# A change to a kernel

A Trainium2 kernel in Tile for eight cores. Each change is traced through the code before it is run; then its result is given, and at the end why.

## The inputs

From the reference program:

~~~python
kernel_name = 'mk_decoder_preln_d1_seqx_r4_6c532a'
~~~

The reference program's inputs, by name, type and shape, before any split over the cores:

~~~text
x: bfloat16 [16, 128, 512]
ctx_2048: bfloat16 [16, 128, 512]
L0_attn_w_qkv: bfloat16 [512, 1536]
L0_attn_w_proj: bfloat16 [512, 512]
L0_xattn_w: bfloat16 [512]
L0_xattn_u: bfloat16 [512]
L0_ffn_Wg: bfloat16 [8, 512]
L0_ffn_W1: bfloat16 [8, 352, 512]
L0_ffn_W2: bfloat16 [8, 352, 512]
L0_ffn_W3: bfloat16 [8, 512, 352]
~~~

## The kernel

This version passes the check below. Lines that stand in the diff are not repeated here, as marked.

~~~python
import functools
import ml_dtypes
import numpy as np
from concourse import bass, mybir
from concourse.libnrt import (
    TRN2_NUM_CORES_PER_NODE,
    PhysicalAddress,
    get_dma_mask_from_physical,
    logical_to_physical_core_id,
)
F32 = mybir.dt.float32
BF = mybir.dt.bfloat16
ALU = mybir.AluOpType
ACTF = mybir.ActivationFunctionType
AX = mybir.AxisListType
NODE = TRN2_NUM_CORES_PER_NODE
CORES = ("core_a", "core_b", "hbm")
MT = (128, 128, 96)
NEG = -1e30
LIM = 41.0
def input_shard_spec():
    return {
        "x": (CORES, None, None),
        "ctx_2048": (CORES, None, None),
        "L0_ffn_W1": (CORES, None, None),
        "L0_ffn_W2": (CORES, None, None),
        "L0_ffn_W3": (CORES, None, None),
    }
@functools.cache
def route(node_id_4):
    phys_of = [logical_to_physical_core_id(lg, node_id_4, trn_type="TRN2") for lg in range(NODE)]
    progs = {}
    for lg, ps in enumerate(phys_of):
        pd = phys_of[lg - lg % 8]
        progs[ps] = (lg % 8, pd, get_dma_mask_from_physical(ps, pd))
    return tuple(progs[p] for p in range(NODE))
def constants():
    p = np.arange(128)
    ident = np.eye(128, dtype=np.float32)
# ... lines 40 to 48 stand in the diff
    rotT[ev, ev + 1] = 1.0
    freqs = (1.0 / 10000.0 ** (np.arange(0, 32, 2, dtype=np.float32) / np.float32(32))).astype(np.float32)
# ... lines 51 to 73 stand in the diff
        w1n = wn[:, 0:1536].rearrange("p (t d) -> p t d", t=3)
# ... lines 75 to 351 stand in the diff
                        pa = PhysicalAddress.from_phys(dst)
                        cc.remote_dma(recv[b][:, rank, :], o[:], remote_sem=cc.sems[b], pid=pa.pnc, routing_id=pa.rid, dma_engine_mask=mask)
                    else:
                        total = sum(bin(m).count("1") for (k, d, m) in r if k and d == arm.pa.phys)
                        if b == 0:
                            cc.wait_entry_barrier(synchronizes=[x[:] for x in recv])
# ... lines 358 to 366 stand in the diff
~~~

## The check

Each version is built for the chip and then run in the instruction-level simulator with its race detector on. The run must end, and the outputs must be finite and agree with the reference within bounds. A version can fail by a data race, a semaphore race, a deadlock, NaN or inf, wrong values, a read of memory that it has not written, or a refusal by the build. The simulator fills memory that was never written with NaN and refuses most reads of bytes that still belong to an earlier tile. Tile gives a tile its slot at its first write; tiles of one tag take their slots in the order in which the code first writes them, while other ready work may be reordered; a deadlock over slots is found when the kernel is built.

## Change 1, to the kernel above

~~~diff
--- before.py
+++ after.py
@@ -40,9 +40,6 @@
     sel = np.zeros((128, 4, 128), np.float32)
     for t in range(4):
         sel[p % 32 == t, t, :] = 1.0
-    sel8 = np.zeros((128, 8, 128), np.float32)
-    for e in range(8):
-        sel8[e, e, :] = 1.0
     rotT = np.zeros((128, 128), np.float32)
     ev = p[::2]
     rotT[ev + 1, ev] = -1.0
@@ -51,23 +48,41 @@
     f = np.outer(np.arange(128, dtype=np.float32), freqs).astype(np.float32)
     pair = (p % 32) // 2
     cos = np.cos(f)[:, pair].T
-    cf = np.sin(f)[:, pair].T.astype(np.float32)
-    cb = np.concatenate([ident, sel.reshape(128, -1), sel8.reshape(128, -1), rotT, cos], 1)
-    return cb.astype(ml_dtypes.bfloat16), cf
+    sin = np.sin(f)[:, pair].T
+    cb = np.concatenate([ident, rotT, cos, sin, sel.reshape(128, -1)], 1).astype(ml_dtypes.bfloat16)
+    cr = np.zeros((2, 1408), np.float32)
+    for i, (a, big) in enumerate(((-1.0, 1e30), (1.0, 1e30), (1.0, -1e30))):
+        cr[0, i * 128 : i * 128 + 128] = a
+        cr[1, i * 128] = big
+    cr[1, 384:] = 1.0
+    return cb, cr.astype(ml_dtypes.bfloat16)
+class Streams:
+    def __init__(self, *streams):
+        self.heap = [[t0, i, g] for i, (t0, g) in enumerate(streams)]
+    def run(self, until):
+        while self.heap and not until():
+            it = min(self.heap, key=lambda h: (h[0], h[1]))
+            try:
+                it[0] += next(it[2])
+            except StopIteration:
+                self.heap.remove(it)
 def kernel(tc, ins, outs):
     nc = tc.nc
     out = outs[0]
-    cb_np, cf_np = constants()
-    cb_d = nc.inline_tensor(cb_np, name="const_bf")
-    cf_d = nc.inline_tensor(cf_np, name="const_f")
+    cb_np, cr_np = constants()
+    cb_d = nc.inline_tensor(cb_np, name="const_b")
+    cr_d = nc.inline_tensor(cr_np, name="const_r")
+    E = mybir.EngineType
     with (
         tc.tile_pool(name="sb", bufs=1) as sb,
         tc.tile_pool(name="ps", bufs=1, space=bass.MemoryType.PSUM) as ps,
+        tc.manual_schedule(engines={E.PE, E.Activation, E.DVE, E.Pool}),
     ):
+        BUFS = {"g": 4, "x": 3, "y": 1}
         xt = [sb.tile([128, 512], BF, name=f"x{b}") for b in range(2)]
         ct = [sb.tile([128, 512], BF, name=f"c{b}") for b in range(2)]
-        cb = sb.tile([128, 1920], BF, name="cb")
-        cf = sb.tile([128, 128], F32, name="cf")
+        cb = sb.tile([128, 1024], BF, name="cb")
+        cr = sb.tile([2, 1408], BF, name="cr")
         wqkv = sb.tile([128, 4, 1536], BF, tag="wqkv", name="wqkv")
         wp = sb.tile([128, 4, 512], BF, name="wp")
         wn = sb.tile([128, 4480], BF, tag="wn", name="wn")
@@ -75,277 +90,380 @@
         w2n = wn[:, 1536:3072].rearrange("p (t d) -> p t d", t=3)
         w3n = wn[:, 3072:4480].rearrange("p (k h) -> p k h", k=4)
         wgn = sb.tile([8, 512], BF, name="wgn")
-        wu = sb.tile([128, 2, 4], BF, name="wu")
         wqkv_d = ins["L0_attn_w_qkv"].rearrange("(k p) n -> p k n", p=128)
+        nc.scalar.dma_start(cb[:, 0:512], cb_d[:, 0:512])
         nc.sync.dma_start(xt[0][:], ins["x"][0])
-        nc.scalar.dma_start(cb[:], cb_d[:])
-        for i in range(2):
+        for i in range(3):
             nc.sync.dma_start(wqkv[:, :, i * 512 : (i + 1) * 512], wqkv_d[:, :, i * 512 : (i + 1) * 512])
-        for wn, nm, q in ((w1n, "L0_ffn_W1", nc.sync), (w2n, "L0_ffn_W2", nc.scalar)):
+        nc.scalar.dma_start(cr[:, 0:384], cr_d[:, 0:384])
+        nc.scalar.dma_start(cr[1:2, 384:1408], cr_d[1:2, 384:1408])
+        nc.gpsimd.dma_start(cr[0:1, 384:896], ins["L0_xattn_w"][None, :])
+        nc.gpsimd.dma_start(cr[0:1, 896:1408], ins["L0_xattn_u"][None, :])
+        for wv, nm in ((w1n, "L0_ffn_W1"), (w2n, "L0_ffn_W2")):
             d = ins[nm][0]
-            q.dma_start(wn[:, 0:2, :], d[0:256, :].rearrange("(t p) d -> p t d", p=128))
-            q.dma_start(wn[0:96, 2, :], d[256:352, :])
-        nc.scalar.dma_start(w3n, ins["L0_ffn_W3"][0].rearrange("(k p) h -> p k h", p=128))
-        nc.scalar.dma_start(cf[:], cf_d[:])
-        nc.sync.dma_start(wqkv[:, :, 1024:1536], wqkv_d[:, :, 1024:1536])
+            nc.sync.dma_start(wv[:, 0:2, :], d[0:256, :].rearrange("(t p) d -> p t d", p=128))
+            nc.sync.dma_start(wv[0:96, 2, :], d[256:352, :])
+        nc.sync.dma_start(w3n, ins["L0_ffn_W3"][0].rearrange("(k p) h -> p k h", p=128))
         nc.sync.dma_start(xt[1][:], ins["x"][1])
-        nc.scalar.dma_start(ct[0][:], ins["ctx_2048"][0])
+        nc.sync.dma_start(cb[:, 512:1024], cb_d[:, 512:1024])
         nc.sync.dma_start(wp[:], ins["L0_attn_w_proj"].rearrange("(k p) n -> p k n", p=128))
-        nc.scalar.dma_start(wgn[:], ins["L0_ffn_Wg"][:, :])
-        with nc.allow_non_contiguous_dma("small"):
-            nc.gpsimd.dma_start(wu[:, 0, :], ins["L0_xattn_w"].rearrange("(c p) -> p c", p=128))
-            nc.gpsimd.dma_start(wu[:, 1, :], ins["L0_xattn_u"].rearrange("(c p) -> p c", p=128))
-        nc.scalar.dma_start(ct[1][:], ins["ctx_2048"][1])
+        nc.sync.dma_start(ct[0][:], ins["ctx_2048"][0])
+        nc.sync.dma_start(ct[1][:], ins["ctx_2048"][1])
+        nc.sync.dma_start(wgn[:], ins["L0_ffn_Wg"][:, :])
         ident = cb[:, 0:128]
-        rotT = cb[:, 1664:1792]
-        cosT = cb[:, 1792:1920]
-        sinT = cf[:, 0:128]
+        rotT = cb[:, 128:256]
+        cosT = cb[:, 256:384]
+        sinT = cb[:, 384:512]
+        nc.scalar.preload_act_table_set("natural_log_exp_and_others")
+        va = [sb.tile([128, 16, 33], BF, name=f"va{b}") for b in range(2)]
+        nm = [sb.tile([128, 4, 32], BF, name=f"nm{b}") for b in range(2)]
+        mm = [sb.tile([128, 513], F32, name=f"m{b}") for b in range(2)]
+        pp = [sb.tile([128, 513], BF, name=f"p{b}") for b in range(2)]
+        qq = [sb.tile([128, 513], BF, name=f"q{b}") for b in range(2)]
+        wloc = [sb.tile([128, 8 * M + 512], BF, name=f"wloc{t}") for t, M in enumerate(MT)]
+        wall = [sb.tile([128, 8, 8 * M + 512], BF, name=f"wall{t}") for t, M in enumerate(MT)]
+        eps = sb.tile([128, 1], F32, name="eps")
         neghalf = sb.tile([128, 1], F32, name="neghalf")
+        nc.gpsimd.memset(eps[:], 1e-5)
         nc.gpsimd.memset(neghalf[:], -0.5)
-        def bank(tag, dt=F32):
-            t = ps.tile([128, 512], dt, tag=tag, bufs={"gu": 4, "x": 3, "y": 1}[tag], name=f"ps_{tag}")
-            return t
-        def transpose4(src, rows=128, cols=128, tag="x"):
-            t = ps.tile([128, 4, 128], BF, tag=tag, bufs={"gu": 4, "x": 3}[tag], name=f"pt_{tag}")
+        for b in range(2):
+            nc.gpsimd.memset(va[b][:, :, 32:33], 1.0)
+            nc.gpsimd.memset(nm[b][:], 0.0)
+            for t in (mm, pp, qq):
+                nc.gpsimd.memset(t[b][:, 0:1], 0.0)
+        nc.gpsimd.memset(wloc[2][:, 8 * 96 :], 0.0)
+        def bank(tag, dt=F32, shape=(128, 512)):
+            return ps.tile(list(shape), dt, tag=tag, bufs=BUFS[tag], name=f"ps_{tag}")
+        def transpose4(src, tag, rows=128, cols=128):
+            t = bank(tag, BF, (128, 4, 128))
             for k in range(4):
                 nc.tensor.transpose(t[0:cols, k, 0:rows], src(k), ident[0:rows, 0:rows])
             return t
-        def layernorm(src, dst, nm):
-            st = sb.tile([128, 6], F32, name=f"st{nm}")
-            mv = sb.tile([128, 2], F32, name=f"mv{nm}")
-            ve = sb.tile([128, 1], F32, name=f"ve{nm}")
-            rs = sb.tile([128, 1], F32, name=f"rs{nm}")
+        def layernorm(src, dst, name):
+            st = sb.tile([128, 6], F32, name=f"st{name}")
+            mv = sb.tile([128, 2], F32, name=f"mv{name}")
+            rs = sb.tile([128, 1], F32, name=f"rs{name}")
             nc.vector.bn_stats(st[:], src)
+            yield 0.75
             nc.vector.bn_aggr(mv[:], st[:])
-            nc.vector.tensor_scalar(ve[:], mv[:, 1:2], 1e-5, None, ALU.add)
-            nc.gpsimd.tensor_tensor(rs[:], ve[:], neghalf[:], ALU.pow)
+            yield 0.2
+            if name in ("a0", "a1", "k0"):
+                nc.scalar.activation(rs[:], mv[:, 1:2], ACTF.Ln, bias=eps[:])
+                nc.scalar.activation(rs[:], rs[:], ACTF.Exp, scale=-0.5)
+            else:
+                nc.gpsimd.tensor_tensor(rs[:], mv[:, 1:2], eps[:], ALU.add)
+                nc.gpsimd.tensor_tensor(rs[:], rs[:], neghalf[:], ALU.pow)
+            yield 0.5
             nc.vector.tensor_scalar(dst, src, mv[:, 0:1], rs[:], ALU.subtract, ALU.mult)
-        def attn_front(b):
+            yield 0.6
+        R = {}
+        def attention(b):
+            px, pw = ("g", "x") if b == 0 else ("x", "y")
             xn = sb.tile([128, 512], BF, tag=f"xn{b}", name=f"xn{b}")
-            layernorm(xt[b][:], xn[:], f"a{b}")
-            tp = transpose4(lambda k: xn[:, k * 128 : (k + 1) * 128])
+            yield from layernorm(xt[b][:], xn[:], f"a{b}")
+            tp = transpose4(lambda k: xn[:, k * 128 : (k + 1) * 128], pw)
             xT = sb.tile([128, 4, 128], BF, name=f"xT{b}")
             nc.scalar.copy(xT[:], tp[:])
-            return xT
-        def qk_side(b, xT, base, nm):
-            pa = bank("gu")
-            pb = bank("gu")
-            for t in range(4):
-                c0 = base + t * 128
-                for k in range(4):
-                    nc.tensor.matmul(pa[:, t * 128 : (t + 1) * 128], lhsT=wqkv[:, k, c0 : c0 + 128], rhs=xT[:, k, :], start=k == 0, stop=k == 3)
-            qb = sb.tile([128, 4, 128], BF, name=f"qb{nm}{b}")
-            nc.scalar.copy(qb[:].rearrange("p t n -> p (t n)"), pa[:])
-            nc.tensor.matmul(pb[:], lhsT=rotT, rhs=qb[:].rearrange("p t n -> p (t n)"), start=True, stop=True)
-            m1 = sb.tile([128, 4, 128], BF, name=f"m1{nm}{b}")
-            m2 = sb.tile([128, 4, 128], BF, name=f"m2{nm}{b}")
-            r = sb.tile([128, 4, 128], BF, name=f"r{nm}{b}")
-            pb3 = pb[:].rearrange("p (t n) -> p t n", t=4)
-            nc.vector.tensor_tensor(m1[:], qb[:], cosT[:, None, :].broadcast_to([128, 4, 128]), ALU.mult)
-            nc.vector.tensor_tensor(m2[:], pb3, sinT[:, None, :].broadcast_to([128, 4, 128]), ALU.mult)
-            nc.vector.tensor_tensor(r[:], m1[:], m2[:], ALU.add)
-            return r
-        def attention(b, xT):
-            qT = qk_side(b, xT, 0, "q")
-            kT = qk_side(b, xT, 512, "k")
-            pv = bank("x")
+            yield 1.2
+            qb, rt, m1 = {}, {}, {}
+            for i, n in enumerate("qk"):
+                pa = bank(px)
+                for t in range(4):
+                    c0 = i * 512 + t * 128
+                    for k in range(4):
+                        nc.tensor.matmul(pa[:, t * 128 : (t + 1) * 128], lhsT=wqkv[:, k, c0 : c0 + 128], rhs=xT[:, k, :], start=k == 0, stop=k == 3)
+                yield 1.1
+                qb[n] = sb.tile([128, 4, 128], BF, name=f"qb{n}{b}")
+                nc.scalar.copy(qb[n][:].rearrange("p t n -> p (t n)"), pa[:])
+                yield 0.1
+            for n in "qk":
+                pb = bank(px)
+                nc.tensor.matmul(pb[:], lhsT=rotT, rhs=qb[n][:].rearrange("p t n -> p (t n)"), start=True, stop=True)
+                m1 = sb.tile([128, 4, 128], BF, name=f"m1{n}{b}")
+                m2 = sb.tile([128, 4, 128], BF, name=f"m2{n}{b}")
+                rt[n] = sb.tile([128, 4, 128], BF, name=f"r{n}{b}")
+                nc.vector.tensor_tensor(m1[:], qb[n][:], cosT[:, None, :].broadcast_to([128, 4, 128]), ALU.mult)
+                yield 0.4
+                nc.vector.tensor_tensor(m2[:], pb[:].rearrange("p (t n) -> p t n", t=4), sinT[:, None, :].broadcast_to([128, 4, 128]), ALU.mult)
+                yield 0.7
+                nc.vector.tensor_tensor(rt[n][:], m1[:], m2[:], ALU.add)
+                yield 0.4
+            qT, kT = rt["q"], rt["k"]
+            pv = bank(pw)
             for k in range(4):
                 nc.tensor.matmul(pv[:], lhsT=xT[:, k, :], rhs=wqkv[:, k, 1024:1536], start=k == 0, stop=k == 3)
-            va = sb.tile([128, 16, 33], BF, name=f"va{b}")
-            nc.gpsimd.memset(va[:, :, 32:33], 1.0)
-            nc.scalar.copy(va[:, :, 0:32], pv[:].rearrange("p (h d) -> p h d", h=16))
-            S = [bank("gu") for _ in range(4)]
+            nc.scalar.copy(va[b][:, :, 0:32], pv[:].rearrange("p (h d) -> p h d", h=16))
+            S = [bank("g") for _ in range(4)]
             for t in range(4):
                 for j in range(4):
                     r = slice(32 * j, 32 * j + 32)
                     nc.tensor.matmul(S[j][:, t * 128 : (t + 1) * 128], lhsT=qT[r, t, :], rhs=kT[r, t, :], start=True, stop=True)
-            nm = sb.tile([128, 4, 32], BF, name=f"nm{b}")
-            nc.gpsimd.memset(nm[:], 0.0)
+            yield 0.8
             for j in range(4):
-                nc.vector.tensor_reduce(nm[:, j, 0:4], S[j][:].rearrange("p (t n) -> p t n", t=4), axis=AX.X, op=ALU.max, negate=True)
-            ptn = ps.tile([128, 128], BF, tag="x", bufs=3, name="ptn")
-            nc.tensor.transpose(ptn[:], nm[:].rearrange("p a b -> p (a b)"), ident)
+                nc.vector.tensor_reduce(nm[b][:, j, 0:4], S[j][:].rearrange("p (t n) -> p t n", t=4), axis=AX.X, op=ALU.max, negate=True)
+                yield 0.6
+            ptn = bank(pw, BF, (128, 128))
+            nc.tensor.transpose(ptn[:], nm[b][:].rearrange("p a b -> p (a b)"), ident)
             nmT = sb.tile([128, 128], BF, name=f"nmT{b}")
             nc.vector.tensor_copy(nmT[:], ptn[:])
             P = sb.tile([128, 4, 4, 128], BF, tag="P", name=f"P{b}")
-            ST = [bank("gu") for _ in range(4)]
+            ST = [bank("g") for _ in range(4)]
             for t in range(4):
                 for j in range(4):
                     r = slice(32 * j, 32 * j + 32)
-                    o = ST[j][:, t * 128 : (t + 1) * 128]
-                    nc.tensor.matmul(o, lhsT=kT[r, t, :], rhs=qT[r, t, :], start=True, stop=False)
-                    nc.tensor.matmul(o, lhsT=cb[r, 128 + t * 128 : 256 + t * 128], rhs=nmT[r, :], start=False, stop=True)
+                    nc.tensor.matmul(ST[j][:, t * 128 : (t + 1) * 128], lhsT=kT[r, t, :], rhs=qT[r, t, :], start=t == 0, stop=False)
+            yield 0.5
+            for t in range(4):
+                for j in range(4):
+                    r = slice(32 * j, 32 * j + 32)
+                    nc.tensor.matmul(ST[j][:, t * 128 : (t + 1) * 128], lhsT=cb[r, 512 + t * 128 : 640 + t * 128], rhs=nmT[r, :], start=False, stop=t == 3)
+            yield 0.7
             for j in range(4):
                 nc.scalar.activation(P[:, j].rearrange("p a b -> p (a b)"), ST[j][:], ACTF.Exp, scale=float(1.0 / np.sqrt(32.0)))
-            O = [bank("x") for _ in range(2)]
+                yield 0.5
+            O = [bank("g") for _ in range(2)]
             for h in range(16):
-                nc.tensor.matmul(O[h // 8][:, (h % 8) * 33 : (h % 8) * 33 + 33], lhsT=P[:, h % 4, h // 4, :], rhs=va[:, h, :], start=True, stop=True)
+                nc.tensor.matmul(O[h // 8][:, (h % 8) * 33 : (h % 8) * 33 + 33], lhsT=P[:, h % 4, h // 4, :], rhs=va[b][:, h, :], start=True, stop=True)
+            yield 0.9
             on = sb.tile([128, 16, 32], BF, name=f"on{b}")
             ri = sb.tile([128, 16], F32, name=f"ri{b}")
             for g in range(2):
                 o3 = O[g][:, 0:264].rearrange("p (h d) -> p h d", h=8)
                 rg = ri[:, g * 8 : g * 8 + 8]
                 nc.vector.reciprocal(rg, o3[:, :, 32])
+                yield 0.15
                 nc.vector.tensor_tensor(on[:, g * 8 : g * 8 + 8, :], o3[:, :, 0:32], rg[:, :, None].broadcast_to([128, 8, 32]), ALU.mult)
+                yield 0.4
             onf = on[:].rearrange("p h d -> p (h d)")
-            tp = transpose4(lambda k: onf[:, k * 128 : (k + 1) * 128])
+            tp = transpose4(lambda k: onf[:, k * 128 : (k + 1) * 128], pw)
             oT = sb.tile([128, 4, 128], BF, name=f"oT{b}")
             nc.scalar.copy(oT[:], tp[:])
+            yield 1.0
             pj = bank("x")
             for k in range(4):
                 nc.tensor.matmul(pj[:], lhsT=oT[:, k, :], rhs=wp[:, k, :], start=k == 0, stop=k == 3)
             x1 = sb.tile([128, 512], F32, name=f"x1{b}")
             nc.vector.tensor_tensor(x1[:], pj[:], xt[b][:], ALU.add)
-            return x1
+            yield 1.7
+            R["x1", b] = x1
         def ctx_side(b):
-            tp = transpose4(lambda k: ct[b][:, k * 128 : (k + 1) * 128])
-            vT = sb.tile([128, 4, 128], BF, name=f"vT{b}")
-            nc.scalar.copy(vT[:], tp[:])
-            return vT
-        def wkv(b, x1, vT):
+            tp = transpose4(lambda k: ct[b][:, k * 128 : (k + 1) * 128], "y")
+            vT = sb.tile([128, 512], BF, name=f"vT{b}")
+            nc.scalar.copy(vT[:], tp[:].rearrange("p c t -> p (c t)"))
+            R["vT", b] = vT
+            yield 0.5
+        def wkv(b):
+            x1, vT = R["x1", b], R["vT", b]
             kn = sb.tile([128, 512], BF, tag=f"xn{b}", name=f"kn{b}")
-            layernorm(x1[:], kn[:], f"k{b}")
-            kp = transpose4(lambda k: kn[:, k * 128 : (k + 1) * 128])
+            yield from layernorm(x1[:], kn[:], f"k{b}")
+            kp = transpose4(lambda k: kn[:, k * 128 : (k + 1) * 128], "x")
             kf = kp[:].rearrange("p c t -> p (c t)")
-            m = sb.tile([128, 513], F32, name=f"m{b}")
-            D = sb.tile([128, 4, 128], F32, tag=f"D{b}", name=f"D{b}")
-            nc.gpsimd.memset(m[:, 0:1], 0.0)
-            nc.vector.tensor_tensor_scan(m[:, 1:513], Wd[:].rearrange("p c t -> p (c t)"), kf, NEG, ALU.add, ALU.max)
-            nc.vector.tensor_tensor(D[:].rearrange("p c t -> p (c t)"), m[:, 0:512], kf, ALU.subtract)
-            nc.vector.memset(D[:, :, 0:1], NEG)
-            A2 = sb.tile([128, 4, 128], BF, name=f"A2{b}")
-            E2 = sb.tile([128, 4, 128], BF, name=f"E2{b}")
-            G = sb.tile([128, 4, 128], BF, name=f"G{b}")
-            dE = sb.tile([128, 512], F32, tag=f"dE{b}", name=f"dE{b}")
-            RA = sb.tile([128, 4, 128], F32, tag=f"RA{b}", name=f"RA{b}")
-            RG = sb.tile([128, 4, 128], F32, tag=f"dE{b}", name=f"RG{b}")
-            fl = lambda t: t[:].rearrange("p c t -> p (c t)")
-            nc.vector.tensor_tensor(dE[:], m[:, 1:513], kf, ALU.subtract)
-            nc.scalar.activation(fl(E2), dE[:], ACTF.Exp, scale=-1.0)
-            for c in range(4):
-                nc.scalar.activation(RA[:, c, :], D[:, c, :], ACTF.Relu, bias=wub[:, 0, c : c + 1], scale=-1.0)
-            nc.scalar.activation(fl(A2), fl(RA), ACTF.Exp, scale=-1.0)
-            for c in range(4):
-                nc.scalar.activation(RG[:, c, :], D[:, c, :], ACTF.Relu, bias=wub[:, 1, c : c + 1])
-            nc.scalar.activation(fl(G), fl(RG), ACTF.Exp, scale=-1.0, bias=c41[:])
-            Ev = sb.tile([128, 4, 128], BF, name=f"Ev{b}")
-            nc.vector.tensor_tensor(fl(Ev), fl(E2), fl(vT), ALU.mult)
-            p = sb.tile([128, 513], BF, tag=f"RA{b}", name=f"p{b}")
-            q = sb.tile([128, 513], BF, name=f"q{b}")
-            nc.gpsimd.memset(p[:, 0:1], 0.0)
-            nc.gpsimd.memset(q[:, 0:1], 0.0)
-            nc.vector.tensor_tensor_scan(q[:, 1:513], fl(A2), fl(E2), 0.0, ALU.mult, ALU.add)
-            nc.vector.tensor_tensor_scan(p[:, 1:513], fl(A2), fl(Ev), 0.0, ALU.mult, ALU.add)
-            den = sb.tile([128, 512], BF, name=f"den{b}")
-            num = sb.tile([128, 512], BF, name=f"num{b}")
-            ld = sb.tile([128, 512], F32, tag=f"D{b}", name=f"ld{b}")
-            rd = sb.tile([128, 512], BF, name=f"rd{b}")
-            y = sb.tile([128, 4, 128], BF, name=f"y{b}")
-            nc.vector.tensor_tensor(den[:], q[:, 0:512], fl(G), ALU.add)
+            kw, ku = bank("x"), bank("x")
+            for i, o in enumerate((kw, ku)):
+                for c in range(4):
+                    oc = o[:, c * 128 : (c + 1) * 128]
+                    nc.tensor.matmul(oc, lhsT=kn[:, c * 128 : (c + 1) * 128], rhs=ident, start=True, stop=False)
+                    nc.tensor.matmul(oc, lhsT=cr[:, 384 + i * 512 + c * 128 : 512 + i * 512 + c * 128], rhs=cr[:, i * 128 : (i + 1) * 128], start=False, stop=True)
+            yield 0.5
+            m, p, q = mm[b], pp[b], qq[b]
+            nc.vector.tensor_tensor_scan(m[:, 1:513], R["Wd"][:], kf, NEG, ALU.add, ALU.max)
+            yield 1.2
+            D = sb.tile([128, 512], F32, tag="D", name=f"D{b}")
+            DA = sb.tile([128, 512], F32, tag="DA", name=f"DA{b}")
+            DE = sb.tile([128, 512], F32, tag="DE", name=f"DE{b}")
+            AG = sb.tile([128, 512], F32, tag="AG", name=f"AG{b}")
+            A2 = sb.tile([128, 512], BF, tag="A2", name=f"A2{b}")
+            E2 = sb.tile([128, 512], BF, tag="E2", name=f"E2{b}")
+            G = sb.tile([128, 512], BF, tag="G", name=f"G{b}")
+            Gv = sb.tile([128, 512], BF, tag="Gv", name=f"Gv{b}")
+            Ev = sb.tile([128, 512], BF, tag="Ev", name=f"Ev{b}")
+            nc.vector.tensor_tensor(D[:], m[:, 0:512], kw[:], ALU.subtract)
+            yield 0.7
+            nc.vector.tensor_scalar(DA[:], D[:], 0.0, None, ALU.min)
+            yield 0.4
+            if b:
+                nc.scalar.preload_act_table_set("natural_log_exp_and_others")
+            nc.scalar.activation(A2[:], DA[:], ACTF.Exp)
+            nc.vector.tensor_scalar(DE[:], D[:], 0.0, None, ALU.max)
+            yield 0.5
+            nc.scalar.activation(E2[:], DE[:], ACTF.Exp, scale=-1.0)
+            nc.vector.tensor_tensor(AG[:], ku[:], m[:, 0:512], ALU.subtract)
+            yield 0.6
+            nc.vector.tensor_scalar(AG[:], AG[:], LIM, None, ALU.min)
+            yield 0.4
+            nc.scalar.activation(G[:], AG[:], ACTF.Exp)
+            nc.vector.tensor_tensor_scan(q[:, 1:513], A2[:], E2[:], 0.0, ALU.mult, ALU.add)
+            yield 1.1
+            nc.gpsimd.tensor_tensor(Gv[:], G[:], vT[:], ALU.mult)
+            den = sb.tile([128, 512], BF, tag="den", name=f"den{b}")
+            num = sb.tile([128, 512], BF, tag="num", name=f"num{b}")
+            ld = sb.tile([128, 512], F32, tag="D", name=f"ld{b}")
+            rd = sb.tile([128, 512], BF, tag="rd", name=f"rd{b}")
+            y = sb.tile([128, 4, 128], BF, tag="y", name=f"y{b}")
+            yf = y[:].rearrange("p c t -> p (c t)")
+            nc.vector.tensor_tensor(den[:], q[:, 0:512], G[:], ALU.add)
+            yield 0.4
             nc.scalar.activation(ld[:], den[:], ACTF.Ln)
+            nc.vector.tensor_tensor(Ev[:], E2[:], vT[:], ALU.mult)
+            yield 0.4
+            nc.vector.tensor_tensor_scan(p[:, 1:513], A2[:], Ev[:], 0.0, ALU.mult, ALU.add)
+            yield 0.3
             nc.scalar.activation(rd[:], ld[:], ACTF.Exp, scale=-1.0)
-            nc.vector.tensor_tensor(fl(G), fl(G), fl(vT), ALU.mult)
-            nc.vector.tensor_tensor(num[:], p[:, 0:512], fl(G), ALU.add)
-            nc.vector.tensor_tensor(fl(y), num[:], rd[:], ALU.mult)
-            yp = transpose4(lambda k: y[:, k, :])
+            yield 0.8
+            nc.vector.tensor_tensor(num[:], p[:, 0:512], Gv[:], ALU.add)
+            yield 0.4
+            nc.vector.tensor_tensor(yf, num[:], rd[:], ALU.mult)
+            yield 0.45
+            yp = transpose4(lambda k: y[:, k, :], "x")
+            yield 0.5
             x2 = sb.tile([128, 512], F32, name=f"x2{b}")
             nc.vector.tensor_tensor(x2[:], yp[:].rearrange("p c t -> p (c t)"), x1[:], ALU.add)
-            return x2
-        def gate(b, x2):
+            yield 0.75
+            R["x2", b] = x2
+        def gate(b):
+            x2 = R["x2", b]
+            nc.scalar.preload_act_table_set("silu_and_others")
             z = sb.tile([128, 512], BF, tag=f"xn{b}", name=f"z{b}")
-            layernorm(x2[:], z[:], f"z{b}")
-            tp = transpose4(lambda k: z[:, k * 128 : (k + 1) * 128])
+            yield from layernorm(x2[:], z[:], f"z{b}")
+            tp = transpose4(lambda k: z[:, k * 128 : (k + 1) * 128], "x")
+            yield 0.45
             zT = sb.tile([128, 4, 128], BF, name=f"zT{b}")
             nc.scalar.copy(zT[:], tp[:])
-            sp = bank("x")
+            R["zT", b] = zT
+            yield 0.6
+            sp = bank("y" if b == 0 else "x")
             for k in range(4):
-                nc.tensor.matmul(sp[:, 0:8], lhsT=zT[:, k, :], rhs=wgT[:, k, :], start=k == 0, stop=k == 3)
+                nc.tensor.matmul(sp[:, 0:8], lhsT=zT[:, k, :], rhs=R["wgT"][:, k, :], start=k == 0, stop=k == 3)
+            R["ready", b] = True
+            yield 0.3
             m8 = sb.tile([128, 8], F32, name=f"m8{b}")
             bi = sb.tile([128, 1], F32, name=f"bi{b}")
             mk = sb.tile([128, 8], F32, name=f"mk{b}")
             th = sb.tile([128, 8], F32, name=f"th{b}")
             wt = sb.tile([128, 8], BF, name=f"wt{b}")
             nc.vector.max(m8[:], sp[:, 0:8])
+            yield 0.15
             nc.vector.tensor_scalar(bi[:], m8[:, 0:1], m8[:, 1:2], -0.5, ALU.add, ALU.mult)
             nc.scalar.activation(th[:], sp[:, 0:8], ACTF.Tanh, bias=bi[:])
             nc.vector.tensor_scalar(mk[:], sp[:, 0:8], m8[:, 1:2], 0.5, ALU.is_ge, ALU.mult)
+            yield 0.5
             nc.vector.scalar_tensor_tensor(wt[:], th[:], 1.0, mk[:], ALU.add, ALU.mult)
-            tw = ps.tile([128, 128], BF, tag="x", bufs=3, name="tw")
+            yield 0.2
+            tw = bank("x", BF, (128, 128))
             nc.tensor.transpose(tw[0:8, :], wt[:], ident)
+            yield 0.2
             wT = sb.tile([8, 128], BF, name=f"wT{b}")
             nc.vector.tensor_copy(wT[:], tw[0:8, :])
+            yield 0.25
             wb = sb.tile([128, 8, 128], BF, name=f"wb{b}")
             for g in range(2):
                 pw = bank("x")
                 for i in range(4):
-                    c0 = 640 + (g * 4 + i) * 128
-                    nc.tensor.matmul(pw[:, i * 128 : (i + 1) * 128], lhsT=cb[0:8, c0 : c0 + 128], rhs=wT[:], start=True, stop=True)
+                    e = g * 4 + i
+                    nc.tensor.matmul(pw[:, i * 128 : (i + 1) * 128], lhsT=ident[0:8, e : e + 1].broadcast_to([8, 128]), rhs=wT[:], start=True, stop=True)
+                yield 0.3
                 nc.scalar.copy(wb[:, g * 4 : g * 4 + 4, :].rearrange("p a b -> p (a b)"), pw[:])
-            return zT, wb
-        def moe(b, x2, zT, wb):
-            yps = bank("y")
-            for t in range(3):
-                M = MT[t]
-                for g in range(2):
-                    pg, pu = bank("gu"), bank("gu")
-                    for i in range(4):
-                        e = g * 4 + i
-                        for o, base in ((pg, 0), (pu, 4 * M)):
+                yield 0.2
+            R["wb", b] = wb
+        def moe(b):
+            x2, zT = R["x2", b], R["zT", b]
+            groups = [(t, g) for t in range(3) for g in range(2)]
+            yps = None
+            h_of = {}
+            for n in range(len(groups) + 1):
+                if n < len(groups):
+                    t, g = groups[n]
+                    M = MT[t]
+                    pg, pu = bank("g"), bank("g")
+                    for o, base in ((pg, 0), (pu, 4 * M)):
+                        for i in range(4):
                             for k in range(4):
                                 c0 = base + k * M
-                                nc.tensor.matmul(o[0:M, i * 128 : (i + 1) * 128], lhsT=wall[t][:, e, c0 : c0 + M], rhs=zT[:, k, :], start=k == 0, stop=k == 3)
+                                nc.tensor.matmul(o[0:M, i * 128 : (i + 1) * 128], lhsT=wall[t][:, g * 4 + i, c0 : c0 + M], rhs=zT[:, k, :], start=k == 0, stop=k == 3)
+                        yield 1.05
+                    while ("wb", b) not in R:
+                        yield 0.2
                     s = sb.tile([128, 512], BF, tag="s", bufs=3, name="s")
-                    s2 = sb.tile([128, 512], BF, tag="s2", bufs=3, name="s2")
-                    h = sb.tile([128, 512], BF, tag="h", bufs=3, name="h")
+                    u2 = sb.tile([128, 512], BF, tag="u2", bufs=3, name="u2")
+                    h = h_of[n] = sb.tile([128, 512], BF, tag="h", bufs=3, name="h")
                     nc.scalar.activation(s[0:M, :], pg[0:M, :], ACTF.Silu)
-                    nc.gpsimd.tensor_tensor(s2[0:M, :], s[0:M, :], wb[0:M, g * 4 : g * 4 + 4, :].rearrange("p a b -> p (a b)"), ALU.mult)
-                    nc.vector.tensor_tensor(h[0:M, :], pu[0:M, :], s2[0:M, :], ALU.mult)
+                    nc.vector.tensor_tensor(u2[0:M, :], pu[0:M, :], R["wb", b][0:M, g * 4 : g * 4 + 4, :].rearrange("p a b -> p (a b)"), ALU.mult)
+                    nc.vector.tensor_tensor(h[0:M, :], u2[0:M, :], s[0:M, :], ALU.mult)
+                if n:
+                    t, g = groups[n - 1]
+                    M = MT[t]
+                    if yps is None:
+                        yps = bank("y")
                     for i in range(4):
-                        e = g * 4 + i
-                        nc.tensor.matmul(yps[:], lhsT=h[0:M, i * 128 : (i + 1) * 128], rhs=wall[t][0:M, e, 8 * M : 8 * M + 512], start=t == 0 and e == 0, stop=t == 2 and e == 7)
+                        nc.tensor.matmul(yps[:], lhsT=h_of[n - 1][0:M, i * 128 : (i + 1) * 128], rhs=wall[t][0:M, g * 4 + i, 8 * M : 8 * M + 512], start=n == 1 and i == 0, stop=n == len(groups) and i == 3)
+                    yield 1.05
             o = sb.tile([128, 512], BF, name=f"o{b}")
             nc.vector.tensor_tensor(o[:], yps[:], x2[:], ALU.add)
-            return o
-        xT0 = attn_front(0)
-        wloc = [sb.tile([128, 8 * M + 512], BF, name=f"wloc{t}") for t, M in enumerate(MT)]
-        wall = [sb.tile([128, 8, 8 * M + 512], BF, name=f"wall{t}") for t, M in enumerate(MT)]
-        nc.gpsimd.memset(wloc[2][:, 8 * 96 :], 0.0)
-        for t, M in enumerate(MT):
-            for i, wn in enumerate((w1n, w2n)):
-                tp = transpose4(lambda k: wn[0:M, t, k * 128 : (k + 1) * 128], rows=M)
-                nc.scalar.copy(wloc[t][:, i * 4 * M : (i + 1) * 4 * M].rearrange("p (k m) -> p k m", k=4), tp[:, :, 0:M])
-            tp = transpose4(lambda k: w3n[:, k, t * 128 : t * 128 + M], cols=M)
-            nc.vector.tensor_copy(wloc[t][0:M, 8 * M : 8 * M + 512].rearrange("p (k m) -> p k m", k=4), tp[0:M])
+            R["o", b] = o
+            yield 0.7
+        def weights():
+            for t, M in enumerate(MT):
+                for i, wv in enumerate((w1n, w2n)):
+                    tp = transpose4(lambda k: wv[0:M, t, k * 128 : (k + 1) * 128], "y", rows=M)
+                    dst = wloc[t][:, i * 4 * M : (i + 1) * 4 * M].rearrange("p (k m) -> p k m", k=4)
+                    (nc.scalar.copy if i else nc.vector.tensor_copy)(dst, tp[:, :, 0:M])
+                    yield 0.9
+                tp = transpose4(lambda k: w3n[:, k, t * 128 : t * 128 + M], "y", cols=M)
+                nc.vector.tensor_copy(wloc[t][0:M, 8 * M : 8 * M + 512].rearrange("p (k m) -> p k m", k=4), tp[0:M])
+                yield 0.5
+                R["cc"].append(R["bcast"].remote_dma_broadcast_einops(wall[t][:], wloc[t][:], remote_sem=R["bcast"].sems[t], repeat="R p f -> S p R f"))
+                yield 0.1
+        def small():
+            pd = bank("y")
+            for c in range(4):
+                nc.tensor.matmul(pd[:, c * 128 : (c + 1) * 128], lhsT=cr[:, 384 + c * 128 : 512 + c * 128], rhs=cr[:, 256:384], start=True, stop=True)
+            Wd = sb.tile([128, 512], F32, name="Wd")
+            nc.scalar.copy(Wd[:], pd[:])
+            R["Wd"] = Wd
+            yield 0.5
+            tg = bank("y", BF, (128, 4, 8))
+            for k in range(4):
+                nc.tensor.transpose(tg[:, k, :], wgn[:, k * 128 : (k + 1) * 128], ident[0:8, 0:8])
+            wgT = sb.tile([128, 4, 8], BF, name="wgT")
+            nc.vector.tensor_copy(wgT[:], tg[:])
+            R["wgT"] = wgT
+            yield 0.2
+        def chain0():
+            yield from attention(0)
+            yield from wkv(0)
+            yield from gate(0)
+        def chain1():
+            yield from attention(1)
+            yield from wkv(1)
+            yield from gate(1)
+        def side():
+            yield from weights()
+            yield from small()
+            yield 0.1
+            yield from ctx_side(0)
+            yield 2.0
+            yield from ctx_side(1)
+        def experts():
+            while ("ready", 0) not in R:
+                yield 0.1
+            yield from moe(0)
+            R["o0"] = True
+            while ("ready", 1) not in R:
+                yield 0.1
+            yield from moe(1)
+        R["cc"] = []
+        streams = Streams((2.3, chain0()), (11.0, chain1()), (9.0, side()), (9.0, experts()))
         with tc.collective(replica_groups=[list(range(8))], shared_outs=[w[:] for w in wall], sems=3) as cc:
-            incs = [cc.remote_dma_broadcast_einops(wall[t][:], wloc[t][:], remote_sem=cc.sems[t], repeat="R p f -> S p R f") for t in range(3)]
+            R["bcast"] = cc
+            streams.run(lambda: len(R["cc"]) == 3)
             for t in range(3):
-                cc.wait_inc(cc.sems[t], incs[t], acquire=[wall[t][:]])
-        wgT = sb.tile([128, 4, 8], BF, name="wgT")
-        tg = ps.tile([128, 4, 8], BF, tag="x", bufs=3, name="tg")
-        for k in range(4):
-            nc.tensor.transpose(tg[:, k, :], wgn[:, k * 128 : (k + 1) * 128], ident[0:8, 0:8])
-        nc.vector.tensor_copy(wgT[:], tg[:])
-        wub = sb.tile([128, 3, 4], F32, name="wub")
-        nc.gpsimd.tensor_scalar(wub[:, 0, :], wu[:, 0, :], -1.0, None, ALU.mult)
-        nc.gpsimd.tensor_scalar(wub[:, 1, :], wu[:, 1, :], -1.0, LIM, ALU.mult, ALU.add)
-        nc.gpsimd.tensor_scalar(wub[:, 2, :], wu[:, 0, :], 1.0, None, ALU.mult)
-        c41 = sb.tile([128, 1], F32, name="c41")
-        nc.gpsimd.memset(c41[:], LIM)
-        Wd = sb.tile([128, 4, 128], F32, name="Wd")
-        nc.gpsimd.tensor_copy(Wd[:], wub[:, 2, :][:, :, None].broadcast_to([128, 4, 128]))
-        nc.gpsimd.memset(Wd[:, :, 0:1], NEG)
-        x10 = attention(0, xT0)
-        vT0 = ctx_side(0)
-        xT1 = attn_front(1)
-        x20 = wkv(0, x10, vT0)
-        x11 = attention(1, xT1)
-        vT1 = ctx_side(1)
-        zT0, wb0 = gate(0, x20)
+                cc.wait_inc(cc.sems[t], R["cc"][t], acquire=[wall[t][:]])
+        streams.run(lambda: ("ready", 1) in R)
         recv = [sb.tile([128, 8, 512], BF, tag=("wqkv", "wn")[b], name=f"recv{b}") for b in range(2)]
         oview = out.rearrange("(r two) t d -> t two r d", two=2)
         with tc.collective(replica_groups=[list(range(8))], shared_outs=[r[:] for r in recv], sems=2) as cc:
             def send(b, o):
-                for arm in tc.SwitchCoreId([mybir.EngineType.Pool, mybir.EngineType.SP], n=NODE if route(0) == route(1) else 4 * NODE):
+                for arm in tc.SwitchCoreId([E.Pool, E.SP], n=NODE if route(0) == route(1) else 4 * NODE):
                     r = route(arm.node_id_4 & 1)
                     rank, dst, mask = r[arm.pa.phys]
                     if rank:
@@ -358,9 +476,7 @@
                         cc.wait_inc(cc.sems[b], total, acquire=[recv[b][:]])
                         nc.sync.dma_start(out[b], o[:])
                         nc.sync.dma_start(oview[:, b, 1:8, :], recv[b][:, 1:8, :])
-            o0 = moe(0, x20, zT0, wb0)
-            x21 = wkv(1, x11, vT1)
-            send(0, o0)
-            zT1, wb1 = gate(1, x21)
-            o1 = moe(1, x21, zT1, wb1)
-            send(1, o1)
+            streams.run(lambda: ("o", 0) in R)
+            send(0, R["o", 0])
+            streams.run(lambda: False)
+            send(1, R["o", 1])
~~~

### Trace

1. Hunks in order.
 - Constants: `sel8` goes. `cb` becomes ident, rotT, cos, sin, sel (1024 columns), and a new `cr` [2,1408] appears.
 - `Streams` interleaves generators by time. `manual_schedule` fixes order on PE, ACT, DVE and Pool. PSUM tags become g 4, x 3, y 1.
 - Loads are reordered, and `cr` is filled by four DMAs.
 - `layernorm` gains an Ln/Exp path. Attention splits the ST matmuls. `wkv` is rewritten around `kw`, `ku` and shared tags. `gate` broadcasts a column of ident. `moe` is pipelined by one group.
 - The weight broadcast runs inside `weights()`. The tail runs the streams around `send`.

2. Constants. ident is 0:128, rotT 128:256, cos 256:384, sin 384:512 and sel 512:1024. The reader `cb[r, 512 + t * 128 : 640 + t * 128]` ends at 1024 for t=3. sin is now bf16, a rounding cos already had. `cb[:, 512:1024]` has its own DMA. The indices agree.

3. Is every byte of `cr` written? Columns 0:384 come from `cr_d` on both rows. Row 1 of 384:1408 comes from `cr_d` and is all 1.0. Row 0 of 384:896 is w, and 896:1408 is u. The largest read is i=1, c=3: 512+512+384=1408. All four regions are disjoint and covered.

4. `kw`: for each c the ident matmul (start=True) gives k transposed. The K=2 matmul adds w·(−1) plus 1·1e30 at t=0, so kw = k−w, with 1e30 in column 0. `ku` = k+u with 1e30 there, and `Wd` = w with −1e30 there. Does start=True on the next c spoil the previous one? It clears bits, not data, over the bank, as the Trainium skill's PSUM page says, and column block c is already complete. No loss.

5. The algebra of `wkv`. Old A2 = exp(−relu(−(m−k)−w)) = exp(min(m−k+w,0)). New D = m−kw, then min 0 and Exp, which is the same. Old E2 = exp(−(m_t−k)) with m_t−k = max(D,0), and the new `DE` is that. Old G = exp(min(41, k+u−m)), and the new `AG` is ku−m capped at `LIM`. At t=0 of each block D is about −1e30, so A2=0 and E2=1, and AG is capped so G=e^41, as before. All are finite. Each DVE instruction has at most one PSUM tensor: kf, kw, ku or yp. `Gv` on Pool takes only SBUF operands.

6. ST accumulation. `start=t == 0` on each ST[j] clears that whole bank. For t=1..3 the bits are clear in fresh columns, so the matmul overwrites. The second loop, start=False, finds the bits set and adds. Row tile j writes only bank ST[j], so no two row tiles share a bank. The yield of 0.5 between the loops lets other streams issue, but into other live banks.

7. Slots: can a stream's first write to a tag be issued before the last read of all its live tiles? The heap is run by hand.
 - chain0 from 2.3: xT 4.35; pa q 5.55; pa k 6.75; pb 7.95 and 9.45; S 10.95; reduces 11.75 to 13.55; ST 14.15; exps 15.35 to 16.85; O 17.35 to 18.95; pj 20.35; wkv 22.05; kp/kw/ku 24.1; scan 24.6; D 25.8; AG 27.4; yp 32.25; x2 32.75; gate 33.5; z transposes 35.55; zT 36.0; sp 36.6; mk 37.05; tw 37.75; pw 38.2 and 38.7; wb set 39.2.
 - chain1 is 8.7 later: pa 14.25 and 15.45; pb 16.65 and 18.15; S 19.65; ST 22.85; O 26.05 to 27.65; pj 29.05; kp/kw/ku 32.8; scan 33.3; D 34.5; AG 36.1; yp 40.95; gate 42.2; sp 45.3.

8. Tag g, four slots. O of chain0 has its last read at 18.95, before chain1's S at 19.65. chain1's last O read is at 27.65, and the experts begin after `R["ready", 0]` at 36.6. `moe` then holds pg,pu of one group; its reads are issued before the next pair. At most four are live.

9. Tag x, three slots. chain0's three at 24.1 close by 27.4, and chain1's pj is at 29.05. The tight place is chain0's yp, read at 32.75, against chain1's three at 32.8. Is the order real? The heap takes 32.75 first, by 0.05, so x2 is issued first and three slots suffice. At 35.55 only ku of chain1 is live (kp and kw closed at 33.3 and 34.5), so the z transposes fit. tw and pw come after 36.1.

10. Tag y, one slot. `weights`, `small`, `ctx_side` and chain1's y tiles are written and read within one step, no yield between. gate(0)'s sp lives 36.6 to 37.05. Side ends about 20.0, and chain1's last y use is 28.05, so nothing falls between. `yps` first appears near 41.4, after wb and a second pg/pu pair. gate(1) takes sp from x. moe(1) opens `yps` only after moe(0) has read its own. No cycle.

11. Shared SBUF tags. P0 is last read at 17.35 and P1 written at 24.05. ld0 is read at 30.6 and D1 written at 34.5. A2 and Ev of b=0 are read by 30.3, y0 at 32.25, Gv0 at 31.4; the b=1 writes come at 35.6 or later. `Wd` exists at 16.2 and is read at 24.6. `vT` exists at 17.0 and 19.5. `wgT` exists at 16.7.

12. Space, in bytes per partition: fixed tiles through wall about 124,500; two attention sets with vT 31,360; P 4,096; wkv tags 17,408; x2, zT, wb, o 12,288; s/u2/h 9,216; Wd 2,048; small ones about 1,600. The total is near 202,500 of about 212,800. It fits, 10 KB spare. PSUM is 4+3+1 = 8 banks.

13. Gate broadcast: `ident[0:8, e : e + 1].broadcast_to([8, 128])` is a stationary operand with step 0. Every column is e's unit vector, so the output is wT[e]. The TensorE page's weight-load column-step range includes 0. `u2` and `h` keep pu·wb·silu; the order changes.

14. Collectives. The third append falls at 16.1, then the waits. Every core has issued its broadcasts before its waits, so no core waits on one that has not sent. recv reuses the `wqkv` and `wn` slots. `streams.run(lambda: ("ready", 1) in R)` ends past chain1's last wqkv read and the last wn transpose. Between send(0) and send(1) the remaining gate(1) and moe(1) steps use no Pool compute. Part of `send` is left out of the diff.

15. `layernorm` for a0, a1, k0: Ln with bias eps, then Exp scale −0.5, is (var+eps)^−0.5. eps is written by a Pool memset before. The others use add and pow on Pool over SBUF. `preload_act_table_set` is a builder call whose internals are not shown; the Trainium skill does say that loads are normally placed before every activation that needs one.

16. Weighing: no certain fault was found. The riskiest new access is chain1's kp/kw/ku on tag x at 32.8, closed by chain0's x2 read of `yp` at 32.75. What remains is bf16 sin shifting a top-2 choice, and unseen builder rules for the preload call. The forecast is a pass.

Verdict before the run: it passes the check (chance of passing: 82 in 100).

### Result

The version passed the check.

## Why change 1 passed

A near version deadlocked:

~~~text
concourse.bass_interp.DeadlockException: Deadlock detected!
Tile ps_y_490 (needed by I-491, InstMatmult from kernel.py::195) is waiting for a slot of tag 'y' of pool 'ps' (bufs=1); all of that tag's slots are held by ps_y_485.
If the tiles on a line above must be live at the same time, raise bufs= for their tag or give some of them another tag.
Core 0, ins I-492, InstMatmult from kernel.py::195 deadlocked waiting for instruction I-491, InstMatmult from kernel.py::195 to start in instruction I-492
Core 0, ins I-493, InstMatmult from kernel.py::195 deadlocked waiting for instruction I-492, InstMatmult from kernel.py::195 to start in instruction I-493
[cut]
~~~

From that version to this one (the hunks that bear on the fault; 4 others are left out):

~~~diff
--- before.py
+++ after.py
@@ -239,19 +237,16 @@
             onf = on[:].rearrange("p h d -> p (h d)")
             tp = transpose4(lambda k: onf[:, k * 128 : (k + 1) * 128], pw)
-            yield 0.4
             oT = sb.tile([128, 4, 128], BF, name=f"oT{b}")
             nc.scalar.copy(oT[:], tp[:])
-            yield 0.65
+            yield 1.0
             pj = bank("x")
             for k in range(4):
                 nc.tensor.matmul(pj[:], lhsT=oT[:, k, :], rhs=wp[:, k, :], start=k == 0, stop=k == 3)
-            yield 1.0
             x1 = sb.tile([128, 512], F32, name=f"x1{b}")
             nc.vector.tensor_tensor(x1[:], pj[:], xt[b][:], ALU.add)
-            yield 0.7
+            yield 1.7
             R["x1", b] = x1
         def ctx_side(b):
             tp = transpose4(lambda k: ct[b][:, k * 128 : (k + 1) * 128], "y")
-            yield 0.4
             vT = sb.tile([128, 512], BF, name=f"vT{b}")
             nc.scalar.copy(vT[:], tp[:].rearrange("p c t -> p (c t)"))
@@ -411,10 +406,8 @@
                 for i, wv in enumerate((w1n, w2n)):
                     tp = transpose4(lambda k: wv[0:M, t, k * 128 : (k + 1) * 128], "y", rows=M)
-                    yield 0.45
                     dst = wloc[t][:, i * 4 * M : (i + 1) * 4 * M].rearrange("p (k m) -> p k m", k=4)
                     (nc.scalar.copy if i else nc.vector.tensor_copy)(dst, tp[:, :, 0:M])
-                    yield 0.5
+                    yield 0.9
                 tp = transpose4(lambda k: w3n[:, k, t * 128 : t * 128 + M], "y", cols=M)
-                yield 0.45
                 nc.vector.tensor_copy(wloc[t][0:M, 8 * M : 8 * M + 512].rearrange("p (k m) -> p k m", k=4), tp[0:M])
                 yield 0.5
@@ -425,5 +418,4 @@
             for c in range(4):
                 nc.tensor.matmul(pd[:, c * 128 : (c + 1) * 128], lhsT=cr[:, 384 + c * 128 : 512 + c * 128], rhs=cr[:, 256:384], start=True, stop=True)
-            yield 0.4
             Wd = sb.tile([128, 512], F32, name="Wd")
             nc.scalar.copy(Wd[:], pd[:])
@@ -433,5 +425,4 @@
             for k in range(4):
                 nc.tensor.transpose(tg[:, k, :], wgn[:, k * 128 : (k + 1) * 128], ident[0:8, 0:8])
-            yield 0.3
             wgT = sb.tile([128, 4, 8], BF, name="wgT")
             nc.vector.tensor_copy(wgT[:], tg[:])
~~~

Tag `y` has one slot, shared by `side` and, since `pw` is "y" for b=1, by `chain1`. Under `manual_schedule` the engines follow the order in which the streams emit, so a `y` tile that stays open across a `yield` while the other stream emits one deadlocks the build if a reader of the new tile then stands ahead of the open tile's last reader on the same engine. Here `ctx_side` runs `transpose4` and `nc.scalar.copy(vT[:], ...)` with no `yield` between; the `y` tiles of `weights`, `small` and `chain1` are closed the same way.

In the near version `weights` takes 2.95 per trip, so `side` reaches `ctx_side(0)` at 9.0+8.85+1.4+0.1 = 19.35 and, through `yield 0.4`, reads the tile only at 19.75. By the yields of the version that passed, `chain1` emits `pv = bank(pw)` at 19.65, inside that window; the hunks left out could shift these times somewhat. If the `va` copy follows `pv` in the same step, as in the version that passed, it then stands on ACT before the `vT` copy that would free the slot: a cycle.

The message names the tag, holder `ps_y_485` and waiter I-491 with its following matmuls. Counting printed lines back from the hunk header puts the `pv` matmul at 196, one past the message's 195, which one left-out line in between would explain; no other matmul stands near, so it is the waiter; the holder is likely the `ctx_side(0)` transpose tile, four transposes fitting between 485 and 490. Now the two context transposes fall at 17.0 and 19.5, each closed at once. The deciding rule comes from the message and the code: one slot, freed only after its last reader.

On a chip. No chip run of this version is shown, and a pass in the simulator leaves that open.

The trace in hindsight. The forecast was right. Step 10 decided it: the `y` tiles of `weights`, `small`, `ctx_side` and `chain1` are "written and read within one step, no yield between". That is the property whose lack stopped the near version.

No step that the verdict rests on is false. Step 14 is wrong in two details. It treats `cc.wait_inc` as a wait where it stands, but the call only declares the count, and the later reads of `wall` wait for it. And no `gate(1)` step remains between the sends: by the yields `gate(1)` ends at 47.9, while `o0` comes near 56. Recounted from the yields, the times of step 7 hold, as do step 10's 20.0 and 28.05, step 9's 32.75 against 32.8, and step 12's total near 202,500 bytes.

The pass settles step 16's doubts for the checker: the bf16 sin and the preload call. Step 14 noted that part of `send` is left out of the diff, and step 15 that the preload call's internals are not shown. Neither was needed for the slot argument.

To carry over. When hand-ordered streams share a one-slot PSUM tag, add up the yields and check that each tile's last read is emitted before another stream emits the tag's next tile. Keeping the write and the read within one step removes the dependence on the clock.
